# A change to a kernel

A Trainium2 kernel in raw Bass. Each change is traced through the code before it is run; then its result is given, and at the end why.

## The inputs

From the reference program:

~~~python
kernel_name = 'mk_macaron_d1_jaxref_r4_16e6c2'
_drawn_inputs = setup_inputs
def setup_inputs(seed: int=0):
    np.random.seed(seed)
    _w = jnp.asarray
    def _L0_attn_setup():
        import jax, jax.numpy as jnp
        import numpy as np
        B, T, C = (4, 1024, 256)
        H = 16
        LS = 64
        EPS = 1e-06
        def rmsnorm(x, w):
            xf = x.astype(jnp.float32)
            y = xf * jax.lax.rsqrt(jnp.mean(xf * xf, axis=-1, keepdims=True) + EPS)
            return y.astype(x.dtype) * w
        key = jax.random.key(seed)
        k1, k2, k3 = jax.random.split(key, 3)
        x = jax.random.normal(k1, (B, T, C), dtype=jnp.float32)
        w_qkv = jax.random.normal(k2, (C, 3 * C), dtype=jnp.float32) * (1.0 / np.sqrt(C))
        ln_w = jnp.ones((C,), dtype=jnp.float32)
        w_proj = jax.random.normal(k3, (C, C), dtype=jnp.float32) * (1.0 / np.sqrt(C))
        return {'x': x, 'w_qkv': w_qkv, 'ln_w': ln_w, 'w_proj': w_proj}
    _L0_attn_in = _L0_attn_setup()
    def _L0_ffn_setup():
        import jax, jax.numpy as jnp
        import numpy as np
        B, S, H = (4, 512, 256)
        E, K = (8, 2)
        I_R, I_S = (4 * H, 8 * H)
        CAP_FACTOR = 1.25
        SCALE = 1.0
        key = jax.random.key(seed)
        ks = jax.random.split(key, 9)
        std = 0.02
        return {'x': jax.random.normal(ks[0], (B, S, H), jnp.float32), 'router_w': std * jax.random.normal(ks[1], (E, H), jnp.float32), 'rg': std * jax.random.normal(ks[2], (E, H, I_R), jnp.float32), 'ru': std * jax.random.normal(ks[3], (E, H, I_R), jnp.float32), 'rd': std * jax.random.normal(ks[4], (E, I_R, H), jnp.float32), 'sg': std * jax.random.normal(ks[5], (H, I_S), jnp.float32), 'su': std * jax.random.normal(ks[6], (H, I_S), jnp.float32), 'sd': std * jax.random.normal(ks[7], (I_S, H), jnp.float32)}
    _L0_ffn_in = _L0_ffn_setup()
    _d = {'L0_attn_x': _L0_attn_in['x'], 'L0_attn_w_qkv': _L0_attn_in['w_qkv'], 'L0_attn_ln_w': _L0_attn_in['ln_w'], 'L0_attn_w_proj': _L0_attn_in['w_proj'], 'L0_ffn_router_w': _L0_ffn_in['router_w'], 'L0_ffn_rg': _L0_ffn_in['rg'], 'L0_ffn_ru': _L0_ffn_in['ru'], 'L0_ffn_rd': _L0_ffn_in['rd'], 'L0_ffn_sg': _L0_ffn_in['sg'], 'L0_ffn_su': _L0_ffn_in['su'], 'L0_ffn_sd': _L0_ffn_in['sd']}
    _x0 = _d['L0_attn_x']
    _d['L0_attn_x'] = jax.random.normal(jax.random.fold_in(jax.random.key(seed), 1), (2, 2048, 256), dtype=_x0.dtype)
    del _x0
    return _d
def setup_inputs(seed=0):
    import zlib
    import numpy as np
    out = dict(_drawn_inputs(seed))
    spreads = {'L0_attn_ln_w': (1.0, 0.2)}
    factors = {'L0_ffn_router_w': 3.758, 'L0_ffn_rg': 3.293, 'L0_ffn_ru': 3.254, 'L0_ffn_rd': 3.248}
    for name, (base, spread) in spreads.items():
        noise = np.random.default_rng([zlib.crc32(name.encode()), seed]).standard_normal(out[name].shape)
        drawn = base * np.exp(spread * noise) if base else spread * noise
        out[name] = jnp.asarray(drawn.astype(out[name].dtype))
    for name, factor in factors.items():
        out[name] = (out[name] * factor).astype(out[name].dtype)
    return out
~~~

## The kernel

This version passes the check below. Parts that the changes do not touch are left out, as marked.

~~~python
import math
from contextlib import ExitStack
import concourse.bass as bass
from concourse import mybir
F32 = mybir.dt.float32
F32R = mybir.dt.float32r
I32 = mybir.dt.int32
ALU = mybir.AluOpType
ACT = mybir.ActivationFunctionType
AX = mybir.AxisListType.X
P = 128
LN_EPS = 1e-5
# ... lines 13 to 15 left out
GROUP = 64
HD = 16
def wait(eng, semaphore, value):
    if value > 0:
        eng.wait_ge(semaphore, value)
def program(nc, x_in, w_qkv, ln_w, w_proj, router_w, rg, ru, rd, sg, su, sd, out):
    B, S, C = x_in.shape
# ... lines 23 to 28 left out
    KC = C // P
# ... lines 30 to 33 left out
    SB = 512
# ... lines 35 to 37 left out
    NEB = 2 * E
    NH = C // HD
    assert C == 256 and KC == 2 and I == 1024 and SU == 2 and NCH == 8 and EBLOCK == (384, 256) and NB == 8
    PIECE = 2 * KC * P + C
    HALF_PIECE = PIECE // 2
    ROW = C + 1 + E
    UNITS = SU + E
# ... lines 45 to 51 stand in the diff
    with ExitStack() as ctx:
        def dram(name, shape, dt):
            return nc.dram_tensor(name, shape, dt, kind="Internal").ap()
        def sb(name, shape, dt, on=ctx):
            return on.enter_context(nc.sbuf_tensor(name, shape, dt))
        def psum(name, shape):
            return ctx.enter_context(nc.psum_tensor(name, shape, F32))
# ... lines 59 to 62 left out
        heads_d = dram("heads_d", [2, 2, PAIRS, PARTS, HD, C], F32)
# ... lines 64 to 75 left out
        causal = sb("causal", [P, GROUP], F32)
# ... lines 77 to 120 left out
        zh = sb("zh", [P, 2, KC, SB], F32R)
        zl = sb("zl", [P, 2, KC, SB], F32R)
        sg_s = sb("sg_s", [P, 2, SB], F32)
        h_s = sb("h_s", [P, 2, SB], F32)
        hh = sb("hh", [P, 2, SB], F32R)
        hl = sb("hl", [P, 2, SB], F32R)
# ... lines 127 to 129 left out
        w0 = sb("w0", [P, 2, NCH, PIECE], F32R, ffn_mem)
        xr = sb("xr", [P, 2, MAXT, ROW], F32, ffn_mem)
        eo = sb("eo", [P, 2, MAXT, C], F32, ffn_mem)
        ffn_mem.close()
        att = ExitStack()
        aw = sb("aw", [P, 2, KC, 4 * C], F32R, att)
# ... lines 136 to 143 stand in the diff
        vv = sb("vv", [P, VDEEP, NH // 2, 2, 64], F32R, att)
        azn = sb("azn", [P, C], F32, att)
        azh = sb("azh", [P, KC, P], F32R, att)
        azl = sb("azl", [P, KC, P], F32R, att)
        qk = sb("qk", [P, 2, C], F32, att)
        p_s = sb("p_s", [P, NH, GROUP], F32, att)
        smax = sb("smax", [P, NH], F32, att)
        ph = sb("ph", [P, NH // 2, P], F32R, att)
        pl = sb("pl", [P, NH // 2, P], F32R, att)
        den_a = sb("den_a", [P, NH], F32, att)
        rden = sb("rden", [P, NH], F32, att)
        y_s = sb("y_s", [P, C], F32, att)
        yh = sb("yh", [P, KC, P], F32R, att)
        yl = sb("yl", [P, KC, P], F32R, att)
        ssq = sb("ssq", [P, 2], F32, att)
        spare = sb("spare", [P, 1], F32, att)
        qke = sb("qke", [P, 2], F32, att)
        qkr = sb("qkr", [P, 2], F32, att)
        ast = sb("ast", [P, 6], F32, att)
        amv = sb("amv", [P, 2, 2], F32, att)
        ave = sb("ave", [P, 2], F32, att)
        ard = sb("ard", [P, 2], F32, att)
        att.close()
# ... lines 167 to 171 left out
        up_p = [gate_up_p[:, 1, :], quad[:, 1, :]]
        names = """const x_l0 x_l1 gate_full silu_done up_full h_done hh_done down_done hl_done hl_fused h_last hh_last hl_last down_last added_last
            warm x_first ln_first ln_late first_rows first_t first_zh
            eo_done shared_added misc_full misc_free st_in0 st_in1 first_in0 first_in1 first_in2 first_in3 wh_done wh_half wl_done
            ln_st ln_a ln_b ln_c ln_v ln_r ln_m ln_var ln_rstd ln_z zh_done zsv0 zsv1 zin0 zin1 r_in rt rt_in rt_mask rt_gap rt_exp
            rt_slot rt_rows scat0 scat1 xr_in0 xr_in1 meta_done
# ... lines 178 to 184 stand in the diff
        FIRST_COUNT = [48, 48, 80, 80]
        FIRST_GROUP = [0, 1, 2, 2, 3, 3, 3, 3]
        FIRST_AT = {0: 2, 1: 4, 2: 6}
        first_bank = lambda h: misc[:, h, :].rearrange("p (k c) -> p k c", k=KC)
        first_half = lambda h: slice(h * SB // 2, (h + 1) * SB // 2)
        x_l = [sm["x_l0"], sm["x_l1"]]
        zsv = [sm["zsv0"], sm["zsv1"]]
        zin = [sm["zin0"], sm["zin1"]]
        st_in = [sm["st_in0"], sm["st_in1"]]
        scat = [sm["scat0"], sm["scat1"]]
        xr_in = [sm["xr_in0"], sm["xr_in1"]]
        sadd = [sm["sadd0"], sm["sadd1"]]
        y_sv = [sm["y_sv0"], sm["y_sv1"]]
        xs_in = [sm["xs_in0"], sm["xs_in1"]]
# ... lines 199 to 206 stand in the diff
            return FB * f + PH[phase] + b
        def chunk(f, phase, b, c):
            return NCH * blk(f, phase, b) + c
        BEHIND = 2
        LAST = chunk(1, "s1", NB - 1, NCH - 1)
        last_half = lambda h: slice(h * SB // 2, (h + 1) * SB // 2)
        def block_steps(k):
            return {"stats": (k - 2, 3), "var0": (k - 2, 4), "var1": (k - 2, 5), "rows": (k - 1, 1), "T": (k - 1, 2), "R": (k - 1, 3),
# ... lines 215 to 218 left out
        STEPS_OF[0][1] = {"stats": (0, 2), "var0": (0, 2), "var1": (0, 3), "rows": (0, 4), "T": (0, 5), "R": (0, 6), "route0": (0, 6),
                          "route1": (0, 7), "route2": (1, 0), "M": (1, 1), "route3": (1, 1), "route4": (1, 2)}
        STEPS_OF[0][2].update(stats=(0, 5), var0=(0, 6), var1=(0, 7))
# ... lines 222 to 266 left out
        LAG = {"stats": 4, "z": 5, "keys": 6, "probs": 7, "out": 8}
# ... lines 268 to 292 left out
        def _(pe):
# ... lines 294 to 300 left out
            def gate(n, z, c, buf, ncol):
                w = W[buf]
                wait(pe, sm["silu_done"], bank_before(n) + 1)
# ... lines 304 to 306 left out
            def up(n, z, c, buf, ncol):
                w = W[buf]
                wait(pe, sm["h_done"], bank_before(n) + 1)
# ... lines 310 to 313 left out
            def out_free(f, phase, b):
                if phase == "e" and b > 1:
                    pe.wait_ge(sm["eo_done"], NEB * f + b - 1)
                elif phase == "e" and b == 1:
                    pe.wait_ge(sm["misc_free"], use[(f, "M", NB - 1)] + 1)
                elif phase == "s1" and b == 0:
                    pe.wait_ge(sm["eo_done"], NEB * f + NEB - 1)
                else:
                    prev = before(phase, b)
                    wait(pe, sm["shared_added"], shared_count(f, *prev) if prev else 2 * NB * f)
# ... lines 324 to 341 left out
            def prep_transposes(f, b):
                m = use[(f, "T", "s0", b)]
                pe.wait_ge(sm["ln_z"], NB * f + b + 1)
                wait(pe, sm["misc_free"], m)
# ... lines 346 to 349 left out
            def row_transposes(f, b, k):
                par = b % 2
                pe.wait_ge(xr_in[par], 16 * (XB * f + b // 2 + 1))
                pe.wait_ge(sm["misc_free"], use[(f, "T", "e", b, k)])
# ... lines 354 to 356 left out
            def router_product(f, b):
                pe.wait_ge(sm["misc_free"], use[(f, "R", "s0", b)])
# ... lines 359 to 367 left out
            def route_product(f, k):
# ... lines 369 to 371 left out
                pe.wait_ge(sm["misc_free"], use[(f, "M", k)])
# ... lines 373 to 375 left out
            def ready(f, phase, b):
                if phase == "s0":
                    pe.wait_ge(sm["misc_free"], use[(f, "T", "s0", b)] + 1)
                elif phase == "e":
                    pe.wait_ge(sm["misc_free"], use[(f, "T", "e", b, KC - 1)] + 1)
# ... lines 381 to 402 left out
            def blocks(f, phase, todo):
                for b in todo:
                    ncol = EBLOCK[b % 2] if phase == "e" else SB
# ... lines 406 to 425 left out
            def z_transpose(t, uses):
                pe.wait_ge(sm["a_zn"], t + 1)
                wait(pe, sm["a_pl"], t - 2)
                if uses:
                    pe.wait_ge(sm["misc_free"], max(uses) + 1)
# ... lines 431 to 434 left out
                pe.wait_ge(sm["a_yn"], t + 1)
                for k in range(KC):
                    last = pe.transpose(quad[:, 1, k * P:(k + 1) * P], y_s[:, k * P:(k + 1) * P], ident[:, :])
                last.then_inc(sm["a_yt"], 1)
            def project(t):
                pe.wait_ge(sm["a_yl"], t + 1)
# ... lines 441 to 463 stand in the diff
                        last = pe.transpose(misc[:, 0, o:o + P], qk[:, j, k * P:(k + 1) * P], ident[:, :])
# ... lines 465 to 471 stand in the diff
                    pe.wait_ge(sm["misc_free"], max(uses) + 1)
                for j in range(NH // 2):
                    last = pe.transpose(misc[:, j // 4, (j % 4) * P:(j % 4 + 1) * P],
# ... lines 475 to 486 stand in the diff
                    o = (j % 4) * P
                    for g, rows in ((1, P), (0, GROUP + 2)):
                        own = slice(GROUP * g, GROUP * g + GROUP)
                        at = (4 * (2 * (j // 4) + g) + j % 4) * P - GROUP * g
                        last = pe.matmul(quad[0:rows, j // 4, o:o + P].rearrange("p (r c) -> p r c", r=2),
# ... lines 492 to 503 stand in the diff
                    o = (j % 4) * P
                    pe.matmul(quad[:, j // 4, o:o + P], ph[:, j, :], vv[:, q, j, :, :].rearrange("p a c -> p (a c)"), start=True, stop=False)
                    last = pe.matmul(quad[:, j // 4, o:o + 64], pl[:, j, :], vv[:, q, j, 0, :], start=False, stop=True)
                last.then_inc(sm["a_y"], 1)
            def uses_by(f, b, c):
                return [u for (uf, *key), u in use.items() if uf == f and key[0] in "TRM" and key[1] != "e"
                        and STEPS_OF[f][key[-1]][key[0]] < (b, c)]
            def fused_step(s):
                f, phase, b, c = fused_chunk(s)
                z, keys, probs, out, ahead = (tile_at(s, stage) for stage in ("z", "keys", "probs", "out", "stats"))
# ... lines 514 to 516 left out
                uses = uses_by(pf, pb, c)
# ... lines 518 to 521 left out
                gate(n, b % 2, c, buf, SB)
# ... lines 523 to 526 left out
                if probs is not None:
                    prob_transposes(probs, z, uses)
                if out is not None:
                    project(out)
                if z is not None:
                    qkv(z, out)
                up(n, b % 2, c, buf, SB)
                if not early_down:
                    down_of(*chunk_before(f, phase, b, c))
# ... lines 536 to 542 stand in the diff
                    up(n + 1, b % 2, c + 1, buf, SB)
                if any(block_at(pf, step, pb, c) is not None for step in ("T", "R", "M")):
                    wait(pe, sm["a_pl"], probs + 1 if probs is not None else upto(s, -LAG["probs"]))
                    wait(pe, sm["a_qkl"], upto(s, 1 - LAG["z"]))
                    prep(pf, pb, c)
# ... lines 548 to 554 stand in the diff
                assert all(block_at(pf, step, pb, c + 1) is None for step in ("T", "R", "M"))
                if ahead is not None:
                    z_transpose(ahead, uses_by(pf, pb, c + 1))
            def fused():
# ... lines 559 to 565 stand in the diff
            def idle_products(n):
                for _ in range(n):
                    pe.matmul(out_p[:, 1, :], ones[:, :], hh[:, 1, :], start=True, stop=True)
            def first_transposes():
                for j in range(BT):
                    pe.wait_ge(*((sm["first_rows"], j + 1) if j < BT - 1 else (sm["ln_z"], 1)))
                    for k in range(KC):
                        o = k * SB // 2 + j % 2 * P
# ... lines 574 to 582 left out
            pe.wait_ge(sm["pool_const"], POOL_CONSTS)
# ... lines 584 to 601 left out
        def _(act):
            def prep_high(f, b):
                act.wait_ge(sm["misc_full"], use[(f, "T", "s0", b)] + 1)
                wait(act, sm["up_full"], NCH * (blk(f, "s0", b) - 1))
                wait(act, zsv[b % 2], 32 * (NB // 2 * f + b // 2))
# ... lines 607 to 615 left out
            def piece_high(f, u, j):
# ... lines 617 to 620 left out
                elif u == 0:
# ... lines 622 to 631 left out
            def silu(n, ncol):
                act.wait_ge(sm["gate_full"], n + 1)
                wait(act, sm["h_done"], n - 1)
                nc.scalar.activation(sg_s[:, n % 2, 0:ncol], gate_p[bank_of(n)][:, 0:ncol], ACT.Silu).then_inc(sm["silu_done"], 1)
            def h_high(n, ncol):
                if n == LAST:
                    act.wait_ge(sm["down_done"], n - 1)
                    for h in range(2):
                        act.wait_ge(sm["h_last"], h + 1)
                        nc.scalar.copy(hh[:, n % 2, last_half(h)], h_s[:, n % 2, last_half(h)]).then_inc(sm["hh_last"], 1)
                    return
                act.wait_ge(sm["h_done"], n + 1)
                wait(act, sm["down_done"], n - 1)
                nc.scalar.copy(hh[:, n % 2, 0:ncol], h_s[:, n % 2, 0:ncol]).then_inc(sm["hh_done"], 1)
# ... lines 646 to 653 left out
            def blocks(f, phase, todo):
                for b in todo:
                    ncol = EBLOCK[b % 2] if phase == "e" else SB
                    for c in range(NCH):
# ... lines 658 to 664 left out
                        h_high(n, ncol)
# ... lines 666 to 669 left out
                        elif phase == "e":
# ... lines 671 to 680 left out
            def values_high(t):
                act.wait_ge(sm["a_v"], t + 1)
                wait(act, sm["a_y"], t + 1 - VDEEP)
                for g in range(2):
                    for r in range(2):
                        src = quad[64 * g:64 * g + 64, 1, 0:C].rearrange("p (j r d) -> p j r d", r=2, d=HD)[:, :, r, :]
                        o = 32 * g + HD * r
                        last = nc.scalar.copy(vv[64 * r:64 * r + 64, t % VDEEP, :, 0, o:o + HD], src)
                last.then_inc(sm["a_vh"], 1)
            def fused_step(s):
                f, phase, b, c = fused_chunk(s)
                z, keys, probs, out, ahead = (tile_at(s, stage) for stage in ("z", "keys", "probs", "out", "stats"))
# ... lines 693 to 695 left out
                if out is not None:
                    act.wait_ge(sm["a_yt"], out + 1)
                    wait(act, sm["a_x"], out)
                    nc.scalar.copy(yh[:, :, :], chunks(quad[:, 1, 0:C])).then_inc(sm["a_yh"], 1)
                silu(n, SB)
                if probs is not None:
                    act.wait_ge(sm["a_pt"], probs + 1)
                    wait(act, sm["a_y"], probs)
                    nc.scalar.copy(ph[:, :, :], pairs).then_inc(sm["a_ph"], 1)
                if z is not None:
                    act.wait_ge(sm["a_qk"], z + 1)
                    wait(act, sm["a_qke"], z)
                    wait(act, sm["a_qkt"], z)
                    for j in range(2):
                        nc.scalar.activation(qk[:, j, :], quad[:, 0, j * C:(j + 1) * C], ACT.Square,
                                             accum_out=ssq[:, j:j + 1]).then_inc(sm["a_sq"], 1)
                    values_high(z)
                h_high(n, SB)
                silu(n + 1, SB)
                if z is not None:
                    heads_high(z)
# ... lines 717 to 731 stand in the diff
            def fused():
                for s in range(FSTEPS):
                    if s == 2:
# ... lines 735 to 741 stand in the diff
            act.wait_ge(sm["r_in"], 16 * KC)
            nc.scalar.copy(router[:, :, 0, :], router_s[:, :, :]).then_inc(sm["rt_in"], 1)
            for h, done in ((0, "first_zh"), (1, "zh_done")):
                act.wait_ge(sm["misc_full" if h else "first_t"], 1)
                nc.scalar.copy(zh[:, 0, :, first_half(h)], first_bank(h)).then_inc(sm[done], 1)
            first_high(1)
# ... lines 748 to 754 left out
        def _(dve):
# ... lines 756 to 790 left out
            def ln_rows(f, b):
                dve.wait_ge(sm["ln_rstd"], NB * f + b + 1)
                wait(dve, scat[b % 2], BT * TOPK * 16 * (NB // 2 * f + b // 2))
# ... lines 794 to 798 left out
            def prep_low(f, b):
                dve.wait_ge(sm["zh_done"], (NB + KC * NEB) * f + b + 1)
                v.tensor_tensor(zl[:, b % 2, :, :], misc[:, :, :], zh[:, b % 2, :, :], ALU.subtract).then_inc(sm["misc_free"], 1)
            def row_low(f, b, k):
                dve.wait_ge(sm["zh_done"], (NB + KC * NEB) * f + NB + KC * b + k + 1)
                ncol = EBLOCK[b % 2]
                v.tensor_tensor(zl[:, b % 2, k, 0:ncol], misc[:, 0, 0:ncol], zh[:, b % 2, k, 0:ncol],
                                ALU.subtract).then_inc(sm["misc_free"], 1)
            def meta(f, b):
                par, q, n = b % 2, b % 4, ETILES[b % 2]
                dve.wait_ge(xr_in[par], 16 * (XB * f + b // 2 + 1))
                wait(dve, sadd[par], SADD[par] * (XB * f + b // 2 - 1))
# ... lines 811 to 813 left out
            def logits(f, b):
                dve.wait_ge(sm["misc_full"], use[(f, "R", "s0", b)] + 1)
                both = misc[:, 0, 0:2 * BT * E].rearrange("p (t a e) -> p t e a", a=2, e=E)
                v.tensor_reduce(lg[:, :, :], both, AX, ALU.add).then_inc(sm["misc_free"], 1)
# ... lines 818 to 824 left out
            def expert_row(f, b, j):
# ... lines 826 to 828 left out
                wait(dve, sadd[par], SADD[par] * (XB * f + b // 2))
# ... lines 830 to 862 left out
            def first_best(values, best, chosen):
                then(v.tensor_reduce(best[:, :], values[:, :, :], AX, ALU.max))
                then(TT(pick[:, :, :], values[:, :, :], over_experts(best), ALU.is_equal))
# ... lines 866 to 868 left out
            def route0(f, k):
                dve.wait_ge(sm["misc_free"], use[(f, "R", "s0", k)] + 1)
# ... lines 871 to 887 left out
            def route3(f, k):
                dve.wait_ge(sm["misc_full"], use[(f, "M", k)] + 1)
                at = misc[:, 0, 0:BT * E].rearrange("p (e t) -> p t e", t=BT)
                then(TS(over[:, :, :], at, float(CAP), FAR, ALU.is_ge, ALU.mult))
                TT(pos[:, :, :], over[:, :, :], at, ALU.add).then_inc(sm["misc_free"], 1)
            def route_slots(f, k):
                dve.wait_ge(sm["misc_free"], use[(f, "M", k)] + 1)
# ... lines 895 to 911 left out
            def h_product(n, ncol):
                dve.wait_ge(sm["silu_done"], n + 1)
                dve.wait_ge(sm["up_full"], n + 1)
                if in_fused(n - 2):
                    wait_hl(dve, n - 2)
                v.tensor_tensor(h_s[:, n % 2, 0:ncol], up_p[bank_of(n)][:, 0:ncol], sg_s[:, n % 2, 0:ncol], ALU.mult).then_inc(sm["h_done"], 1)
# ... lines 918 to 936 left out
            def prep_others(f, b, c):
                for step, run in (("route0", route0), ("route1", route1), ("route2", route2), ("route3", route_slots), ("route4", route4),
                                  ("rows", ln_rows), ("stats", ln_stats), ("var0", ln_var0), ("var1", ln_var1)):
# ... lines 940 to 949 left out
            def blocks(f, phase, todo):
                for b in todo:
                    ncol = EBLOCK[b % 2] if phase == "e" else SB
                    prev = before(phase, b)
                    for c in range(NCH):
# ... lines 955 to 961 left out
                        h_product(n, ncol)
# ... lines 963 to 970 left out
                        if phase == "s0":
# ... lines 972 to 976 left out
                            elif n == 1:
                                route1(0, 0)
                                first_low(4)
                            elif n <= 4:
                                first_low(n + 3)
                            prep(f, b, c)
                        elif phase == "e":
# ... lines 984 to 989 left out
                        elif b == 0 and 1 <= c <= ETILES[1]:
                            expert_row(f, NEB - 1, c - 1)
            def fused_low(n):
                dve.wait_ge(sm["hh_done"], n + 1)
                v.tensor_tensor(hl[:, n % 2, :], h_s[:, n % 2, :], hh[:, n % 2, :], ALU.subtract).then_inc(sm["hl_fused"], 1)
            chunks = lambda ap: ap.rearrange("p (k c) -> p k c", k=KC)
            pairs = misc[:, :, :].rearrange("p b (j c) -> p (b j) c", c=P)
            def stats(t):
                m = t % 2
                dve.wait_ge(sm["shared_added"], shared_count(0, "s1", t // BT))
                v.bn_stats(ast[:, :], xtile(t)).then_inc(sm["av"], 1)
                dve.wait_ge(sm["av"], 3 * t + 1)
                v.bn_aggr(amv[:, m, :], ast[:, :]).then_inc(sm["av"], 1)
                dve.wait_ge(sm["av"], 3 * t + 2)
                v.tensor_scalar(ave[:, m:m + 1], amv[:, m, 1:2], LN_EPS, None, ALU.add).then_inc(sm["av"], 1)
            def normal(t):
                m = t % 2
                dve.wait_ge(sm["a_rs"], t + 1)
                wait(dve, sm["a_t"], t)
                v.tensor_scalar(azn[:, :], xtile(t), amv[:, m, 0:1], ard[:, m:m + 1], ALU.subtract, ALU.mult).then_inc(sm["a_zn"], 1)
            def values_low(t):
                dve.wait_ge(sm["a_vh"], t + 1)
                q = t % VDEEP
                for g in range(2):
                    for r in range(2):
                        src = quad[64 * g:64 * g + 64, 1, 0:C].rearrange("p (j r d) -> p j r d", r=2, d=HD)[:, :, r, :]
                        o = 32 * g + HD * r
                        rows = slice(64 * r, 64 * r + 64)
                        last = v.tensor_tensor(vv[rows, q, :, 1, o:o + HD], src, vv[rows, q, :, 0, o:o + HD], ALU.subtract)
                last.then_inc(sm["a_vl"], 1)
            def qk_normal(t):
                dve.wait_ge(sm["a_qr"], t + 1)
                wait(dve, sm["a_qkt"], t)
                for j in range(2):
                    last = v.scalar_tensor_tensor(out=qk[:, j, :], in0=quad[:, 0, j * C:(j + 1) * C], scalar=qkr[:, j:j + 1],
                                                  in1=lnw[:, :], op0=ALU.mult, op1=ALU.mult)
                last.then_inc(sm["a_qn"], 1)
# ... lines 1027 to 1033 stand in the diff
                dve.wait_ge(sm["a_s"], t + 1)
                wait(dve, sm["a_pt"], t)
                v.tensor_tensor(p_s[:, :, :], quad[:, :, :].rearrange("p b (h c) -> p (b h) c", c=GROUP),
                                causal[:, :].unsqueeze(1).broadcast_to([P, NH, GROUP]), ALU.add).then_inc(sm["a_masked"], 1)
            def highest(t):
                dve.wait_ge(sm["a_masked"], t + 1)
                wait(dve, sm["a_sub"], t)
                v.tensor_reduce(smax[:, :], p_s[:, :, :], AX, ALU.max).then_inc(sm["a_max"], 1)
            def outputs(t):
                dve.wait_ge(sm["a_y"], t + 1)
                wait(dve, sm["a_yt"], t)
                yp = quad[:, :, :].rearrange("p b (j a c) -> p (b j) c a", a=2, c=64)
                for g in range(2):
                    rows = slice(64 * g, 64 * g + 64)
                    last = v.tensor_reduce(y_s[rows, :].rearrange("p (j c) -> p j c", c=2 * HD), yp[rows, :, 32 * g:32 * g + 32, :], AX, ALU.add)
                last.then_inc(sm["a_ysum"], 1)
                dve.wait_ge(sm["a_rden"], t + 1)
                dve.wait_ge(sm["a_ysum"], t + 1)
                y_heads = y_s[:, :].rearrange("p (h d) -> p h d", d=HD)
                v.tensor_tensor(y_heads, y_heads, rden[:, :].unsqueeze(2).broadcast_to([P, NH, HD]), ALU.mult).then_inc(sm["a_yn"], 1)
            def inverse_sums(t):
                dve.wait_ge(sm["a_den"], t + 1)
                wait(dve, sm["a_yn"], t)
                v.reciprocal(rden[:, :], den_a[:, :]).then_inc(sm["a_rden"], 1)
            def row_sums(t):
                dve.wait_ge(sm["a_exp"], t + 1)
                wait(dve, sm["a_yn"], t)
                v.tensor_reduce(den_a[:, :], p_s[:, :, :], AX, ALU.add).then_inc(sm["a_den"], 1)
# ... lines 1062 to 1068 left out
            def fused_step(s):
                f, phase, b, c = fused_chunk(s)
                z, keys, probs, out, ahead = (tile_at(s, stage) for stage in ("z", "keys", "probs", "out", "stats"))
# ... lines 1072 to 1075 left out
                if ahead is not None and c:
                    stats(ahead)
# ... lines 1078 to 1084 left out
                elif c == 0:
                    add_shared(0 if prev[0] == "s1" else 1, *prev)
                if ahead is not None and c:
                    normal(ahead)
                if out is not None:
                    dve.wait_ge(sm["a_x"], out + 1)
# ... lines 1091 to 1102 stand in the diff
                if z is not None:
# ... lines 1104 to 1112 stand in the diff
                if z is not None:
                    heads_low(z)
                if keys is not None:
# ... lines 1116 to 1128 stand in the diff
                        dve.wait_ge(sm["aw_h"], 1)
                        v.tensor_tensor(aw[:, 1, :, :], aw_s[:, :, :], aw[:, 0, :, :], ALU.subtract).then_inc(sm["aw_l"], 1)
                    if s == LAG["stats"]:
                        dve.wait_ge(sm["a_const"], 1)
                    fused_step(s)
                others(FSTEPS - 1, 0)
# ... lines 1135 to 1179 left out
            last.then_inc(sm["misc_free"], 1)
            dve.wait_ge(sm["pool_const"], POOL_CONSTS)
# ... lines 1182 to 1197 left out
        def _(pool):
            g = nc.gpsimd
            k = [0]
            def then(ins):
                k[0] += 1
                ins.then_inc(sm["pool_const"], 1)
                pool.wait_ge(sm["pool_const"], k[0])
# ... lines 1205 to 1212 left out
            for row in range(0, P, GROUP):
                own = causal[row:row + GROUP, :]
                then(g.affine_select(out=own, in_=own, compare_op=ALU.is_ge, fill=-3.0e38, base=0,
                                     pattern=[[-1, GROUP]], channel_multiplier=1))
# ... lines 1217 to 1219 left out
            for dst, src, args in ((tok[:, :], itok[:, 0:NT], dict(pattern=[[P, NT]], base=0, channel_multiplier=1)),
                                   (prio[:, :, :], tile_expert(NT), dict(pattern=[[0, BT], [-1, E]], base=E, channel_multiplier=0)),
                                   (base[:, :, :], tile_expert(2 * NT), dict(pattern=[[0, BT], [CAP, E]], base=0, channel_multiplier=0))):
                then(g.iota(src, **args))
                then(g.tensor_copy(dst, src))
            assert k[0] == POOL_CONSTS, k[0]
            def attention_pads():
# ... lines 1227 to 1236 stand in the diff
                g.memset(vv[:, :, :, :, :].bitcast(F32), 0.0).then_inc(sm["a_const"], 1)
                pool.wait_ge(sm["a_const"], 1)
            def root(t):
                m = t % 2
                pool.wait_ge(sm["av"], 3 * t + 3)
                g.tensor_tensor(ard[:, m:m + 1], ave[:, m:m + 1], mhalf[:, 0:1], ALU.pow).then_inc(sm["a_rs"], 1)
            def piece_low(j):
                pool.wait_ge(sm["wh_done"], piece_of(1, 0, j) + 1)
                w = W[buf_of(1, 0)]
                g.tensor_tensor(w[:, 1, j, :], stage[:, j % 2, :], w[:, 0, j, :], ALU.subtract).then_inc(sm["wl_done"], 1)
            def fused_step(s):
                f, phase, b, c = fused_chunk(s)
                z, keys, ahead = (tile_at(s, stage) for stage in ("z", "keys", "stats"))
                n = chunk(f, phase, b, c)
                if ahead is not None:
                    root(ahead)
                if z is not None:
                    pool.wait_ge(sm["a_qke"], z + 1)
                    g.tensor_tensor(qkr[:, :], qke[:, :], mhalf[:, 0:2], ALU.pow).then_inc(sm["a_qr"], 1)
                prep_fused(s)
                if keys is not None:
                    pool.wait_ge(sm["a_max"], keys + 1)
                    g.tensor_tensor(p_s[:, :, :], p_s[:, :, :],
                                    smax[:, :].unsqueeze(2).broadcast_to([P, NH, GROUP]), ALU.subtract).then_inc(sm["a_sub"], 1)
                refill = c - 2 if phase == "s1" and b == NB - 1 else c + NCH - 2 if phase == "s0" and b == 0 else -1
                if 0 <= refill < NCH:
                    piece_low(refill)
                    piece_low(refill + 1)
            def ln(f, k):
# ... lines 1266 to 1294 left out
            def expert_sums(f):
                for b in range(NEB):
                    par, q = b % 2, b % 4
                    wait(pool, sadd[1 - par], SADD[1 - par] * (XB * f + (b + 1) // 2))
# ... lines 1299 to 1309 left out
            def first_low(j):
                pool.wait_ge(sm["wh_done"], j + 1)
                wait(pool, sm["wl_done"], j)
# ... lines 1313 to 1337 left out
        def _(sp):
            def load_piece(f, u, j):
# ... lines 1340 to 1342 left out
                if 1 <= u <= E:
                    e = u - 1
                    rows = lambda w: w[e].rearrange("(k p) i -> p k i", p=P)[:, :, j * P:(j + 1) * P]
                    gate, up, down = rows(rg), rows(ru), rd[e, j * P:(j + 1) * P, :]
                else:
                    i0 = (0 if u == 0 else NCH) + j
                    rows = lambda w: w.rearrange("(k p) i -> p k i", p=P)[:, :, i0 * P:(i0 + 1) * P]
                    gate, up, down = rows(sg), rows(su), sd[i0 * P:(i0 + 1) * P, :]
# ... lines 1351 to 1354 left out
            def save_z(f, b):
                sp.wait_ge(sm["misc_free"], use[(f, "T", "s0", b)] + 1)
                cols = slice(b * SB, (b + 1) * SB)
                sp.dma_start(zh_d[:, :, cols], zh[:, b % 2, :, :].bitcast(F32)).then_inc(zsv[b % 2], 16)
                sp.dma_start(zl_d[:, :, cols], zl[:, b % 2, :, :].bitcast(F32)).then_inc(zsv[b % 2], 16)
            def load_z(f, phase, b):
                sp.wait_ge(sm["up_full"], NCH * (blk(f, phase, b) - 1))
                sp.wait_ge(zsv[b % 2], 32 * (NB // 2 * f + b // 2 + 1))
                cols = slice(b * SB, (b + 1) * SB)
                sp.dma_start(zh[:, b % 2, :, :].bitcast(F32), zh_d[:, :, cols]).then_inc(zin[b % 2], 16)
                sp.dma_start(zl[:, b % 2, :, :].bitcast(F32), zl_d[:, :, cols]).then_inc(zin[b % 2], 16)
            def load_rows(f, b):
                par, n = b % 2, ETILES[b % 2]
                if b >= 2:
                    sp.wait_ge(sm["misc_free"], use[(f, "T", "e", b - 2, KC - 1)] + 1)
# ... lines 1370 to 1378 left out
            def load_x(b):
                wait(sp, x_l[b % 2], 16 * (b // 2))
                sp.dma_start(x[:, BT * b:BT * b + BT, :], x_rows[:, BT * b:BT * b + BT, :]).then_inc(x_l[b % 2], 16)
            def load_sums(f, b):
                wait(sp, xs_in[b % 2], 16 * (NB // 2 * f + b // 2))
                sp.dma_start(x[:, BT * b:BT * b + BT, :], y_rows[f][:, BT * b:BT * b + BT, :]).then_inc(xs_in[b % 2], 16)
            INIT_TILES = E * CAP // P // NB
            def init_slots(f, i):
                sp.dma_start(slots_d[f].rearrange("(t p) c -> p t c", p=P)[:, i * INIT_TILES:(i + 1) * INIT_TILES, :],
                             empty[:, :].unsqueeze(1).broadcast_to([P, INIT_TILES, ROW])).then_inc(sm["init"], 16)
# ... lines 1389 to 1397 stand in the diff
                                     src[:, j, :].bitcast(F32)).then_inc(landed[par], 16)
# ... lines 1399 to 1414 stand in the diff
                sp.dma_start(aw_s[:, :, 0:3 * C], w_qkv.rearrange("(k p) d -> p k d", p=P)).then_inc(sm["aw_in"], 16)
                sp.dma_start(aw_s[:, :, 3 * C:4 * C], w_proj.rearrange("(k p) d -> p k d", p=P)).then_inc(sm["aw_in"], 16)
                sp.dma_start(lnw[:, :], ln_w.rearrange("(a c) -> a c", a=1).broadcast_to([P, C])).then_inc(sm["aw_in"], 16)
                for par in range(2):
                    sp.wait_ge(sadd[par], SADD[par] * XB)
                for b in range(NB):
                    load_sums(0, b)
                for s in range(FSTEPS):
# ... lines 1423 to 1425 left out
                    if phase == "s1" and b == NB - 1:
# ... lines 1427 to 1431 left out
                        elif c > 2:
# ... lines 1433 to 1439 left out
                            save_z(1, 1)
                    if phase == "s0" and b == 1:
                        if c == 2:
                            save_base(1, 0)
                        if c == 4:
                            save_z(1, 2)
# ... lines 1446 to 1452 stand in the diff
                    if f and b < BEHIND:
                        continue
                    for (pb, c), j in PIECE_AT[f].items():
                        if pb == b and (f or j >= 2):
                            load_piece(f, 1, j)
                    if b < NB - 1:
# ... lines 1459 to 1494 left out
            def first_piece(j):
                st_ = raw[:, j, :]
                rows = lambda w: w.rearrange("(k p) i -> p k i", p=P)[:, :, j * P:(j + 1) * P]
                sp.dma_start(st_[:, 0:KC * P].rearrange("p (k i) -> p k i", k=KC), rows(sg)).then_inc(first_in[j], 16)
                sp.dma_start(st_[:, KC * P:2 * KC * P].rearrange("p (k i) -> p k i", k=KC), rows(su)).then_inc(first_in[j], 16)
# ... lines 1500 to 1519 left out
            sp.wait_ge(sm["pool_const"], POOL_CONSTS)
# ... lines 1521 to 1556 left out
~~~

## The check

Each version is built for the chip and then run in the instruction-level simulator with its race detector on. The run must end, and the outputs must be finite and agree with the reference within bounds. A version can fail by a data race, a semaphore race, a deadlock, NaN or inf, wrong values, a read of memory that it has not written, or a refusal by the build. The simulator fills memory that was never written with NaN and refuses most reads of bytes that still belong to an earlier tile.

## Change 1, to the kernel above

~~~diff
--- before.py
+++ after.py
@@ -45,7 +45,8 @@
     FB = SU * NB + NEB
     VDEEP = 3
     PAIRS = C // HD // 2
-    PARTS = 4
+    PARTS = 3
+    HROWS = PARTS * HD
     MAXSLOT = E * CAP - 1
     x_rows = x_in.rearrange("b s c -> (b s) c").rearrange("(t p) c -> p t c", p=P)
     out_rows = out.rearrange("b s c -> (b s) c").rearrange("(t p) c -> p t c", p=P)
@@ -136,8 +137,8 @@
         raw_att = ExitStack()
         aw_s = sb("aw_s", [P, KC, 4 * C], F32, raw_att)
         raw_att.close()
-        k_t = sb("k_t", [P, NH // 2, 2, P], F32R, att)
-        q_t = sb("q_t", [P, NH, 2, GROUP], F32R, att)
+        k_t = sb("k_t", [2 * HROWS, NH // 2, 2, P], F32R, att)
+        q_t = sb("q_t", [2 * HROWS, NH, 2, GROUP], F32R, att)
         qkh = sb("qkh", [P, 2, C], F32R, att)
         qkl = sb("qkl", [P, 2, C], F32R, att)
         lnw = sb("lnw", [P, C], F32, att)
@@ -178,7 +179,7 @@
             sadd0 sadd1 y_sv0 y_sv1 xs_in0 xs_in1 o_sv0 o_sv1 init
             aw_in aw_h aw_l av a_zn a_rs a_qke a_qr a_sub a_t a_zh a_zl a_qk a_v a_sq a_qn a_s
             a_exp a_pt a_ph a_pl a_vh a_vl a_y a_yn a_yt a_yh a_yl a_o a_x a_pad a_const a_qkt a_qkh a_qkl
-            qkh_sv0 qkh_sv1 qkl_sv0 qkl_sv1 q_in0 q_in1 k_in0 k_in1 a_masked a_ysum a_max a_rden a_den pool_const""".split()
+            qkh_sv0 qkh_sv1 qkl_sv0 qkl_sv1 heads_in0 heads_in1 a_masked a_ysum a_max a_rden a_den pool_const""".split()
         sm = {n: sem(n) for n in names}
         W = [w0, w1]
         first_in = [sm["first_in0"], sm["first_in1"], sm["first_in2"], sm["first_in3"]]
@@ -199,8 +200,7 @@
         o_sv = [sm["o_sv0"], sm["o_sv1"]]
         qkh_sv = [sm["qkh_sv0"], sm["qkh_sv1"]]
         qkl_sv = [sm["qkl_sv0"], sm["qkl_sv1"]]
-        q_in = [sm["q_in0"], sm["q_in1"]]
-        k_in = [sm["k_in0"], sm["k_in1"]]
+        heads_in = [sm["heads_in0"], sm["heads_in1"]]
         PH = {"s0": 0, "e": NB, "s1": NB + NEB}
         LEN = {"s0": NB, "e": NEB, "s1": NB}
         def blk(f, phase, b):
@@ -441,23 +441,20 @@
                 split_product(quad[:, 1, C:2 * C], [(yh[:, k, :], yl[:, k, :], aw[:, 0, k, 3 * C:4 * C], aw[:, 1, k, 3 * C:4 * C])
                                                     for k in range(KC)], KC).then_inc(sm["a_x"], 1)
             def qkv(t, out):
-                pe.wait_ge(sm["a_zl"], t + 1)
-                wait(pe, sm["a_vl"], t)
-                wait(pe, sm["a_qn"], t)
-                wait(pe, sm["a_masked"], t - 1)
-                if out is not None:
-                    pe.wait_ge(sm["a_ysum"], out + 1)
+                if out is None:
+                    pe.wait_ge(sm["a_zl"], t + 1)
+                    wait(pe, sm["a_masked"], t - 1)
                 for dst, c0, c1, done in ((quad[:, 0, :], 0, 2 * C, "a_qk"), (quad[:, 1, 0:C], 2 * C, 3 * C, "a_v")):
                     if c0 and out is not None:
                         pe.wait_ge(sm["a_o"], out + 1)
                     split_product(dst, [(azh[:, k, :], azl[:, k, :], aw[:, 0, k, c0:c1], aw[:, 1, k, c0:c1])
                                         for k in range(KC)], KC).then_inc(sm[done], 1)
-            def head_transposes(t, uses):
+            def head_transposes(t):
                 pe.wait_ge(sm["a_qn"], t + 1)
-                wait(pe, sm["a_pl"], t - 1)
-                wait(pe, sm["a_qkl"], t)
-                if uses:
-                    pe.wait_ge(sm["misc_free"], max(uses) + 1)
+                if t >= 2:
+                    pe.wait_ge(sm["a_pl"], t - 1)
+                else:
+                    wait(pe, sm["a_qkl"], t)
                 for j in range(2):
                     for k in range(KC):
                         o = j * C + k * P
@@ -465,7 +462,6 @@
                 last.then_inc(sm["a_qkt"], 1)
             def prob_transposes(t, z, uses):
                 pe.wait_ge(sm["a_exp"], t + 1)
-                wait(pe, sm["a_pl"], t)
                 pe.wait_ge(sm["a_qkl"], z if z is not None else NT)
                 pe.wait_ge(sm["a_zl"], z + 1 if z is not None else NT)
                 if uses:
@@ -475,12 +471,10 @@
                                         p_s[:, 2 * j:2 * j + 2, :].rearrange("p h d -> p (h d)"), ident[:, :])
                 last.then_inc(sm["a_pt"], 1)
             def scores(t, z, out):
-                pe.wait_ge(q_in[t % 2], 16 * (t // 2 + 1))
-                pe.wait_ge(k_in[t % 2], 32 * (t // 2 + 1))
+                pe.wait_ge(heads_in[t % 2], 48 * (t // 2 + 1))
                 if z is not None:
-                    pe.wait_ge(sm["a_qn"], z + 1)
                     pe.wait_ge(sm["a_vl"], z + 1)
-                if out is not None:
+                elif out is not None:
                     pe.wait_ge(sm["a_o"], out + 1)
                 queries = q_t[:, :, :, :].rearrange("p i a c -> p (i a c)")
                 for j in range(NH // 2):
@@ -492,12 +486,12 @@
                                          queries[:, at:at + rows],
                                          k_t[:, j, :, own], start=(g == 1), stop=True, skip_group_check=(g == 0))
                 last.then_inc(sm["a_s"], 1)
-            def values(t, keys, out):
-                pe.wait_ge(sm["a_pl"], t + 1)
-                pe.wait_ge(sm["a_vl"], t + 1)
+            def values(t, z, keys, out):
+                if z is None:
+                    pe.wait_ge(sm["a_pl"], t + 1)
                 if keys is not None:
                     pe.wait_ge(sm["a_masked"], keys + 1)
-                if out is not None:
+                elif out is not None:
                     pe.wait_ge(sm["a_o"], out + 1)
                 q = t % VDEEP
                 for j in range(NH // 2):
@@ -536,7 +530,7 @@
                 loaded(f, phase, b, c + 1)
                 gate(n + 1, b % 2, c + 1, buf, SB)
                 if z is not None:
-                    head_transposes(z, uses)
+                    head_transposes(z)
                 if keys is not None:
                     scores(keys, z, out)
                 if c == 0:
@@ -548,7 +542,7 @@
                 if c:
                     up(n + 1, b % 2, c + 1, buf, SB)
                 if probs is not None:
-                    values(probs, keys, out)
+                    values(probs, z, keys, out)
                 if c == 0:
                     out_free(f, phase, b)
                 down_of(f, phase, b, c)
@@ -559,7 +553,7 @@
                 for s in range(FSTEPS):
                     if s == LAG["stats"]:
                         pe.wait_ge(sm["aw_l"], 1)
-                        pe.wait_ge(sm["a_pad"], 3)
+                        pe.wait_ge(sm["a_pad"], 2)
                         pe.wait_ge(sm["eo_done"], NEB)
                     fused_step(s)
                 pe.wait_ge(sm["a_o"], NT)
@@ -717,15 +711,16 @@
                 prep(pf, pb, c)
                 if 0 <= refill < NCH:
                     piece_high(1, 0, refill)
-                h_high(n + 1, SB)
                 if keys is not None:
                     nc.scalar.activation(spare[:, :], mhalf[:, 0:1], ACT.Exp)
-                    act.wait_ge(sm["a_sub"], keys + 1)
-                    nc.scalar.activation(p_s[:, :, :], p_s[:, :, :], ACT.Exp, scale=float(HD) ** -0.5).then_inc(sm["a_exp"], 1)
+                h_high(n + 1, SB)
                 if ahead is not None:
                     act.wait_ge(sm["a_t"], ahead + 1)
                     wait(act, sm["a_v"], ahead)
                     nc.scalar.copy(azh[:, :, :], chunks(misc[:, 1, 0:C])).then_inc(sm["a_zh"], 1)
+                if keys is not None:
+                    act.wait_ge(sm["a_sub"], keys + 1)
+                    nc.scalar.activation(p_s[:, :, :], p_s[:, :, :], ACT.Exp, scale=float(HD) ** -0.5).then_inc(sm["a_exp"], 1)
                 prep(pf, pb, c + 1)
                 if 0 <= refill < NCH:
                     piece_high(1, 0, refill + 1)
@@ -735,7 +730,7 @@
                         act.wait_ge(sm["aw_in"], 48)
                         nc.scalar.copy(aw[:, 0, :, :], aw_s[:, :, :]).then_inc(sm["aw_h"], 1)
                     if s == LAG["stats"]:
-                        act.wait_ge(sm["a_pad"], 3)
+                        act.wait_ge(sm["a_pad"], 2)
                         act.wait_ge(sm["a_const"], 1)
                     fused_step(s)
             first_high(0)
@@ -1027,7 +1022,7 @@
             def heads_low(t):
                 dve.wait_ge(sm["a_qkh"], t + 1)
                 if t:
-                    dve.wait_ge(qkl_sv[(t - 1) % 2], 64 * ((t - 1) // 2 + 1))
+                    dve.wait_ge(qkl_sv[(t - 1) % 2], 32 * ((t - 1) // 2 + 1))
                 v.tensor_tensor(qkl[:, :, :], misc[:, 0, :].rearrange("p (j c) -> p j c", j=2), qkh[:, :, :],
                                 ALU.subtract).then_inc(sm["a_qkl"], 1)
             def masked(t):
@@ -1091,12 +1086,7 @@
                     v.tensor_tensor(xtile(out), quad[:, 1, C:2 * C], xtile(out), ALU.add).then_inc(sm["a_o"], 1)
                 if probs is not None:
                     row_sums(probs)
-                if ahead is not None and c == 0:
-                    stats(ahead)
-                if probs is not None:
                     inverse_sums(probs)
-                if ahead is not None and c == 0:
-                    normal(ahead)
                 if probs is not None:
                     dve.wait_ge(sm["a_ph"], probs + 1)
                     v.tensor_tensor(pl[:, :, :], pairs, ph[:, :, :], ALU.subtract).then_inc(sm["a_pl"], 1)
@@ -1104,9 +1094,13 @@
                     dve.wait_ge(sm["a_sq"], 2 * z + 2)
                     wait(dve, sm["a_qr"], z)
                     v.tensor_scalar(qke[:, :], ssq[:, :], 1.0 / C, RMS_EPS, ALU.mult, ALU.add).then_inc(sm["a_qke"], 1)
-                h_product(n, SB)
+                if c:
+                    h_product(n, SB)
                 if z is not None:
                     qk_normal(z)
+                if not c:
+                    h_product(n, SB)
+                if z is not None:
                     values_low(z)
                 others(s - 1, 1)
                 fused_low(n)
@@ -1116,13 +1110,16 @@
                     masked(keys)
                     highest(keys)
                 h_product(n + 1, SB)
+                if ahead is not None and not c:
+                    stats(ahead)
+                    normal(ahead)
                 banks(s)
                 if probs is not None:
                     outputs(probs)
-                fused_low(n + 1)
                 if ahead is not None:
                     dve.wait_ge(sm["a_zh"], ahead + 1)
                     v.tensor_tensor(azl[:, :, :], chunks(misc[:, 1, 0:C]), azh[:, :, :], ALU.subtract).then_inc(sm["a_zl"], 1)
+                fused_low(n + 1)
             def fused():
                 for s in range(FSTEPS):
                     if s == 2:
@@ -1227,10 +1224,8 @@
                 pool.wait_ge(sm["aw_l"], 1)
                 g.memset(q_t[:, :, 1, :].bitcast(F32), 0.0).then_inc(sm["a_pad"], 1)
                 pool.wait_ge(sm["a_pad"], 1)
-                g.memset(k_t[0:64, :, 1, :].bitcast(F32), 0.0).then_inc(sm["a_pad"], 1)
+                g.memset(k_t[:, :, :, :].bitcast(F32), 0.0).then_inc(sm["a_pad"], 1)
                 pool.wait_ge(sm["a_pad"], 2)
-                g.memset(k_t[64:128, :, 0, :].bitcast(F32), 0.0).then_inc(sm["a_pad"], 1)
-                pool.wait_ge(sm["a_pad"], 3)
             def attention_consts():
                 for par in range(2):
                     pool.wait_ge(sadd[par], SADD[par] * XB)
@@ -1389,9 +1384,7 @@
             def save_heads(t, src, done, landed, parts):
                 par = t % 2
                 sp.wait_ge(done, t + 1)
-                if t >= 2:
-                    sp.wait_ge(q_in[par], 16 * (t // 2))
-                    sp.wait_ge(k_in[par], 32 * (t // 2))
+                wait(sp, heads_in[par], 48 * (t // 2))
                 for j in range(2):
                     for part in parts[j]:
                         sp.dma_start(heads_d[par, j, :, part, :, :],
@@ -1399,16 +1392,16 @@
             def load_heads(t):
                 par = t % 2
                 sp.wait_ge(qkh_sv[par], 64 * (t // 2 + 1))
-                sp.wait_ge(qkl_sv[par], 64 * (t // 2 + 1))
-                sp.wait_ge(sm["a_pad"], 3)
+                sp.wait_ge(qkl_sv[par], 32 * (t // 2 + 1))
+                sp.wait_ge(sm["a_pad"], 2)
                 wait(sp, sm["a_s"], t)
                 rows = heads_d[par].rearrange("q h a d t -> q (h a d) t")
                 sp.dma_start(q_t[:, :, 0, :].rearrange("p (x m) t -> p x m t", x=2 * KC).bitcast(F32),
-                             rows[0].rearrange("(m p) (x t) -> p x m t", p=P, t=GROUP)).then_inc(q_in[par], 16)
+                             rows[0].rearrange("(m p) (x t) -> p x m t", p=2 * HROWS, t=GROUP)).then_inc(heads_in[par], 16)
                 for r in range(2):
-                    mine = rows[1].rearrange("(m r p) (c t) -> r p c m t", r=2, p=GROUP, c=KC)[r]
-                    sp.dma_start(k_t[GROUP * r:GROUP * r + GROUP, :, r, :].rearrange("p (c m) t -> p c m t", c=KC).bitcast(F32),
-                                 mine).then_inc(k_in[par], 16)
+                    mine = rows[1].rearrange("(m r p) (c t) -> r p c m t", r=2, p=HROWS, c=KC)[r]
+                    sp.dma_start(k_t[HROWS * r:HROWS * r + HROWS, :, r, :].rearrange("p (c m) t -> p c m t", c=KC).bitcast(F32),
+                                 mine).then_inc(heads_in[par], 16)
             def fused():
                 load_z(0, "s1", 1)
                 sp.wait_ge(sm["down_done"], NCH * blk(0, "s1", 0))
@@ -1446,7 +1439,7 @@
                     z = tile_at(s, "z")
                     if z is not None:
                         save_heads(z, qkh, sm["a_qkh"], qkh_sv, ((0, 2), (0, 1)))
-                        save_heads(z, qkl, sm["a_qkl"], qkl_sv, ((1, 3), (2, 3)))
+                        save_heads(z, qkl, sm["a_qkl"], qkl_sv, ((1,), (2,)))
                         load_heads(z)
             def shared_phase_0(f):
                 for b in range(NB):
~~~

### Trace

1. Hunks in order.
   - PARTS goes 4→3 and HROWS = 48. k_t and q_t get 96 partitions.
   - q_in/k_in merge into heads_in.
   - PE waits are thinned in qkv, head_transposes, prob_transposes, scores and values, touching PSUM quad and misc.
   - a_pad waits go 3→2.
   - ACT moves the `spare` Exp before h_high(n+1), and the p_s Exp after the azh copy.
   - heads_low waits for 32 per tile instead of 64.
   - DVE: with c == 0, stats and normal move from around inverse_sums to after h_product(n+1). h_product(n) goes behind qk_normal when c == 0. The azl subtract goes before fused_low(n+1).
   - Pool clears q_t's second half, then all of k_t.
   - SP saves three parts and loads with p=96 and p=48.

2. Layout: do the three parts still form the product? rows is [8*3*16 = 384, 256]. For q, `(m p)` with p=96 gives m=4 and x=4, so x*m = 16 = NH. For k, `(m r p)` with r=2, p=48 gives m=4 and c=2, so 8 = NH // 2. High q sits in parts 0 and 2 and low q in part 1. High k sits in 0 and 1 and low k in 2. The sum is hh + lh + hl, dropping only low times low. Both matmul operands have 96 partitions from partition 0. The starts at partition 48 are DMA destinations only. The shapes agree.

3. Zeros: `g.memset(k_t[:, :, :, :]...)` runs after `pool.wait_ge(sm["aw_l"], 1)`. k_t is 8*2*128*4 = 8192 bytes per partition, exactly aw_s's 2*1024*4, and aw_l means aw_s has been read. The loads then wait for a_pad 2 and write only the diagonal blocks. a_pad ends at 2, which matches every printed wait.

4. Counts: a load posts 16 + 2*16 = 48 on heads_in[par], and scores waits for 48*(t//2+1). Can load t+2 mix its increments with load t's? It waits for a_s ≥ t+2, so scores(t) has already seen the full count. Low saves are one DMA per j, 32 in all, as heads_low and load_heads wait. High saves remain at 64.

5. Removed PE waits, middle trip s=10, taking tile = s − LAG: ahead 6, z 5, keys 4, probs 3, out 2.
   - qkv(5) lost a_zl ≥ 6, but prob_transposes just before it waits for `z + 1` = 6.
   - It lost a_vl ≥ 5 and a_qn ≥ 5. In step 9, scores waited for a_vl 5 and head_transposes for a_qn 5.
   - It lost a_masked ≥ 4, but values in step 9 waited for keys+1 = 4.
   - It lost a_ysum ≥ 3, but project waits on a_yl, which comes after a_yn.
   - prob_transposes(3) lost a_pl ≥ 3. head_transposes(4) in step 9 waited for a_pl 3.
   - values(3) lost a_pl ≥ 4, but head_transposes(5) waits for 4. scores and qkv cover a_vl and a_o.

6. First trips of the same: z=1 has no earlier scores, so does anything order values_low(0) before qkv(1)? The wait is a_zl ≥ 2. DVE issues that subtract after values_low(0), and the Trainium skill's page on TensorE calls DVE strict FIFO. values_low itself already puts its increment only on the last of four instructions. head_transposes(0) and (1) lost misc_free. z_transpose one step earlier waited for its uses, and the assert bars T, R and M at c+1. Last trips: at s=37, z is None, scores takes the `elif` for a_o, and values waits for a_pl. At s=38, keys is None and values waits for a_o. The thinning holds.

7. ACT order: azh(ahead) waits for a_t, from z_transpose at the end of PE's step. Does PE need the delayed Exp of keys before that? Its first printed wait for that a_exp is prob_transposes of the next step. h_high(n+1) needs h_done, which DVE posts without the Exp. No cycle appears here.

8. DVE order with c == 0: who depends on stats(ahead)? Pool's fused_step is unchanged and starts with
   `if ahead is not None: root(ahead)`, where root holds `pool.wait_ge(sm["av"], 3 * t + 3)`.
   Only after that come `pool.wait_ge(sm["a_qke"], z + 1)` and the pow that increments a_qr. DVE's qk_normal(z) has `dve.wait_ge(sm["a_qr"], t + 1)`. The old code issued stats(ahead) before inverse_sums, so before qk_normal. The new code issues it after qk_normal, heads_low, masked and h_product(n+1).

9. Trips by hand, with two chunks a step and eight a block, so that c is 0 every fourth step.
   - s=4: ahead=0, z None. No qk_normal exists. stats(0) runs late, av reaches 3, and root(0) passes.
   - s=5, 6, 7: c = 2, 4, 6. `if ahead is not None and c: stats(ahead)` comes early, so av reaches 6, 9, 12. a_qr reaches 1, 2, 3 for z = 0, 1, 2.
   - s=8: c=0, ahead=4, z=3. Pool stops in root(4) on av ≥ 15, with av at 12. DVE posts a_qke=4, then stops in qk_normal(3) on a_qr ≥ 4, with a_qr at 3. av 13 to 15 come only from stats(4), later in DVE's own stream.

10. Could another writer free it? In the printed code av is incremented only in stats, and a_qr only by Pool's line behind root. The hidden `others` runs ln_stats, which is a different step. fused_chunk is hidden, but any step with c == 0 and both ahead and z present closes the same loop, and such a step recurs each block. Both engines take their waits in program order, so no timing avoids it.

11. The azl move: azl waits for a_zh, which needs a_t. PE's down of chunk n+1 falls in a later step, so fused_low(n+1) coming later adds no printed cycle. It does not alter step 9.

12. Weighing: layout, counts, zero fill and the thinned PE waits hold on the printed lines. The certain fault is the cycle DVE qk_normal(3) → Pool a_qr → root(4) → DVE stats(4), first met at the first c == 0 step with a z tile. The run is expected to stop there, before any output can be compared.

Verdict before the run: it deadlocks (chance of passing: 3 in 100).

### Result

The version deadlocked.

~~~text
DeadlockException: Deadlock detected!
simulate(): machine quiescent with 17 timeline(s) still parked — deadlock:
  core 0 I-18264: parked on SemWait { wait: SyncWait { sync_type: semaphore, id: 106, ant_name: Some("h_done"), wait_mode: sem_ge_imm, wait_value: Some(209), wait_reg: None }, receive_overhead_ns: 4 }
  core 0 I-23895: parked on SemWait { wait: SyncWait { sync_type: semaphore, id: 180, ant_name: Some("a_qr"), wait_mode: sem_ge_imm, wait_value: Some(4), wait_reg: None }, receive_overhead_ns: 11 }
  core 0 I-28780: parked on SemWait { wait: SyncWait { sync_type: semaphore, id: 176, ant_name: Some("av"), wait_mode: sem_ge_imm, wait_value: Some(15), wait_reg: None }, receive_overhead_ns: 35 }
[cut]
~~~

## Trying a fix

Steps 8 and 9 found this: DVE's `a_qr` wait for 4 is qk_normal(3), and Pool's `av` wait for 15 is root(4). Moving root behind Pool's `a_sub` line at c == 0 matches DVE's new order and keeps the late stats.

~~~diff
--- before.py
+++ after.py
@@ -1244,5 +1244,5 @@
                 z, keys, ahead = (tile_at(s, stage) for stage in ("z", "keys", "stats"))
                 n = chunk(f, phase, b, c)
-                if ahead is not None:
+                if ahead is not None and c:
                     root(ahead)
                 if z is not None:
@@ -1254,4 +1254,6 @@
                     g.tensor_tensor(p_s[:, :, :], p_s[:, :, :],
                                     smax[:, :].unsqueeze(2).broadcast_to([P, NH, GROUP]), ALU.subtract).then_inc(sm["a_sub"], 1)
+                if ahead is not None and not c:
+                    root(ahead)
                 refill = c - 2 if phase == "s1" and b == NB - 1 else c + NCH - 2 if phase == "s0" and b == 0 else -1
                 if 0 <= refill < NCH:
~~~

Pool now raises a_qr before it waits for stats(4); DVE reaches stats after highest, then waits for a_rs, which root supplies. Root stays ahead of piece_low, whose second piece follows ACT's azh copy and so needs normal. The new risk is the left-out prep_fused: it must not need DVE work after normal. No count changes. A race in a thinned wait could still have been hidden by the deadlock. Chance of passing: 77 in 100.

The patched version passed the check.

The run confirms that the cycle is gone and that no second fault stood behind it in the check; the patched version was not run on a chip. The patch cures the fault and keeps every line of the change. It gives up only an early `root(ahead)` at c == 0, which now follows Pool's `p_s` subtract. By the printed lines, directly behind the `a_qr` increment would also break the cycle (not run).

## Why change 1 failed

The deciding rule is in-order issue within each engine: an instruction behind a parked wait cannot release another engine. The TensorE page of the Trainium skill calls the VectorE and GpSimdE queues strict FIFO.

Before the change, DVE issued `stats(ahead)` ahead of `inverse_sums`, hence ahead of `qk_normal`, so Pool's `root` could pass first.

A chip would hang too (not run), because no timing frees either wait.

The trace in hindsight. The forecast of a deadlock was right. Steps 8 and 9 decide the case and hold. Step 10 could not see `fused_chunk` and `others`; the message fits s=8 with c == 0 and no other source for `av`. Step 11 leaned on where `down_of` for chunk n+1 is issued, partly hidden behind `early_down`; the patched version keeps that azl order and passes. The thinned PE waits, the three-part layout, the 48-count on `heads_in` and the two-step zero fill of steps 2 to 6 also stand in the patched version. The trace did not name the `h_done` wait for 209, which is likely ACT's `h_high(208)`: at c == 0 `h_product(n, SB)` now also sits behind `qk_normal`.

To carry over. When a producer is moved later in one engine's stream, list the waits it now stands behind, and check whether the release of any of them stands, directly or through another engine, behind the wait that consumes the producer. Do this for the branch condition that the move is tied to, here c == 0 with both ahead and z present.
